# A change to a kernel

A Trainium2 kernel in raw Bass. Each change is traced through the code before it is run; then its result is given, and at the end why.

## The inputs

From the reference program:

~~~python
kernel_name = 'mk_gnn_ffn_d4_gnn_r32_7aec33'
~~~

The reference program's inputs, by name, type and shape:

~~~text
x: float32 [3125, 256]
src: int32 [53125]
dst: int32 [53125]
edge_attr_3: float32 [53125, 3]
edge_weight: float32 [53125]
L0_gnn_W_neigh: float32 [256, 256]
L0_gnn_W_self: float32 [256, 256]
L0_gnn_b_self: float32 [256]
L0_ffn_attention_mask: float32 [8, 1, 1, 128]
L0_ffn_wr: float32 [256, 1]
L0_ffn_br: float32 [1]
L0_ffn_w1: float32 [256, 1024]
L0_ffn_b1: float32 [1024]
L0_ffn_w2: float32 [1024, 256]
L0_ffn_b2: float32 [256]
L1_gnn_W: float32 [256, 256]
L1_gnn_a_src: float32 [8, 32]
L1_gnn_a_dst: float32 [8, 32]
L1_gnn_edge_W: float32 [256, 3]
L1_gnn_edge_b: float32 [256]
L1_gnn_bias: float32 [256]
L1_ffn_gate_w: float32 [256, 8]
L1_ffn_gate_b: float32 [8]
L1_ffn_w1: float32 [8, 256, 1024]
L1_ffn_b1: float32 [8, 1024]
L1_ffn_w2: float32 [8, 1024, 256]
L1_ffn_b2: float32 [8, 256]
L2_gnn_weight_l: float32 [256, 256]
L2_gnn_bias_l: float32 [256]
L2_gnn_weight_r: float32 [256, 256]
L2_gnn_bias_r: float32 [256]
L2_ffn_gamma: float32 [256]
L2_ffn_beta: float32 [256]
L2_ffn_Wr: float32 [256, 8]
L2_ffn_br: float32 [8]
L2_ffn_W1: float32 [8, 256, 512]
L2_ffn_b1: float32 [8, 512]
L2_ffn_W2: float32 [8, 512, 256]
L2_ffn_b2: float32 [8, 256]
L3_gnn_W1: float32 [256, 128]
L3_gnn_b1: float32 [128]
L3_gnn_W2: float32 [128, 256]
L3_gnn_b2: float32 [256]
L3_ffn_W1: float32 [256, 1024]
L3_ffn_b1: float32 [1024]
L3_ffn_Wg: float32 [1024, 8]
L3_ffn_bg: float32 [8]
L3_ffn_Wd: float32 [8, 1024, 256]
L3_ffn_bd: float32 [8, 256]
~~~

## The kernel

This version passes the check below. Parts that the changes do not touch are left out, as marked.

~~~python
import concourse.bass as bass
from concourse import mybir
from concourse.bass import ds
from contextlib import ExitStack
F32, I32, U32 = mybir.dt.float32, mybir.dt.int32, mybir.dt.uint32
ALU, ACT, AX = mybir.AluOpType, mybir.ActivationFunctionType, mybir.AxisListType
P = 128
NODES, D = 3125, 256
EDGES = 53125
NT = 26
ROWS = NT * P
FULL = NODES // P
REST = NODES - FULL * P
ET = 416
# ... lines 15 to 19 left out
LN_FIRST = 12
LANES = 4
BF16 = mybir.dt.bfloat16
ST = 25
# ... lines 24 to 31 left out
def tensors(nc, g, stack):
    def sb(name, shape, dt=F32):
        return stack.enter_context(nc.sbuf_tensor(g.tag + name, shape, dt))
    g.x = sb("x_nodes", [P, NT, D])
    g.xn = sb("xn_nodes", [P, NT, D])
# ... lines 37 to 48 left out
    g.eps = sb("eps", [P, 1])
    g.stats = sb("ln_stats", [P, NT, 6])
    g.mv = sb("ln_mean_var", [P, NT, 2])
    g.rstd = sb("ln_rstd", [P, NT])
# ... lines 53 to 57 left out
    g.weights = nc.dram_tensor("edge_weights", (CELLS * SRC, 1), F32).ap()
    g.weights_in = [nc.alloc_semaphore(f"weights_in{k}") for k in range(LANES)]
    g.ps = [stack.enter_context(nc.psum_tensor(f"bank{b}", [P, 512], F32)) for b in range(8)]
# ... lines 61 to 67 stand in the diff
        df = stack.enter_context(nc.sbuf_tensor(g.tag + "dst_f", [P, ET], F32))
        first = stack.enter_context(nc.sbuf_tensor(g.tag + "pair_first", [1, ET // 2, 2], F32))
        of_pair = lambda v: v.rearrange("o (p k) -> o p k", k=2)[:, :, 0:1]
        block = stack.enter_context(nc.Block(g.tag + "load_graph"))
        @block.sync
        def _(sp):
# ... lines 74 to 82 stand in the diff
            nc.gpsimd.iota(g.iota[:, :], [[1, 2 * P]], base=0, channel_multiplier=0,
                           allow_small_or_imprecise_dtypes=True).then_inc(consts, 1)
# ... lines 85 to 108 left out
        def _(pe):
            pe.wait_ge(win, 2)
            pe.wait_ge(consts, 7)
            nc.tensor.matmul(g.ps[0][:, 0:ET], g.ones[0:1, :], first[0:1, :, :].rearrange("o p k -> o (p k)"), start=True, stop=True).then_inc(win_sum, 1)
def landed(eng, lanes, t):
    eng.wait_ge(lanes[t % LANES], 16 * (t // LANES + 1))
def place_counts(nc, g, pool, lo, hi):
    for t in range(lo, hi):
        if t >= LANES:
            landed(pool, g.counts_in, t - LANES)
        nc.gpsimd.indirect_dma_start(g.counts, bass.IndirectOffsetOnAxis(ap=g.cell[:, t:t + 1].bitcast(U32), axis=0),
                                     g.repeats[:, t:t + 1], None).then_inc(g.counts_in[t % LANES], 16)
def place_weights(nc, g, pool, lo, hi):
    for t in range(lo, hi):
        if t >= LANES:
            landed(pool, g.weights_in, t - LANES)
        nc.gpsimd.indirect_dma_start(g.weights, bass.IndirectOffsetOnAxis(ap=g.share_cell[:, t:t + 1].bitcast(U32), axis=0),
                                     g.shares[:, t:t + 1], None).then_inc(g.weights_in[t % LANES], 16)
def place_weights_beside(nc, g, pool, lo, hi, signal, first, steps):
# ... lines 128 to 134 stand in the diff
        shift = stack.enter_context(nc.sbuf_tensor(g.tag + "ln_shift", [P, NT], F32))
        block = stack.enter_context(nc.Block(g.tag + "layer_norm"))
        halves, BY_ACT = ((0, LN_FIRST), (LN_FIRST, NT)), LN_FIRST + 4
        @block.vector
# ... lines 139 to 144 stand in the diff
                    nc.vector.bn_aggr(g.mv[:, t, :], g.stats[:, t, :]).then_inc(aggr, 1)
            def invert(h):
                lo, hi = halves[h]
                dve.wait_ge(root, h + 1)
# ... lines 149 to 160 left out
        def _(act):
# ... lines 162 to 172 left out
            act.wait_ge(shifted, 2)
            normalize(LN_FIRST, BY_ACT)
        @block.sync
# ... lines 176 to 187 stand in the diff
        nc.scalar.activation(idx[:, h * H:(h + 1) * H], g.srcc[:, ds(U * i + h * H, H)], ACT.Copy).then_inc(copied, 1)
def copy_next_indices(nc, g, act, i, h, idx, copied, used):
    act.wait_ge(used, U * i + (h + 2) * H)
    nc.scalar.activation(idx[:, (1 - h) * H:(2 - h) * H], g.srcc[:, ds(U * i + (h + 1) * H, H)], ACT.Copy).then_inc(copied, 1)
# ... lines 192 to 200 left out
def turn_sums(nc, g, name, chunks, den_t=None, den=None):
    with ExitStack() as stack:
        turned, back = nc.alloc_semaphore(g.tag + name + "_turned"), [nc.alloc_semaphore(g.tag + name + f"_back{k}") for k in range(2)]
        block = stack.enter_context(nc.Block(g.tag + name + "_turn_sums"))
# ... lines 205 to 216 left out
        def _(dve):
            for t in range(0, NT, 2):
                dve.wait_ge(turned, t + 1)
                last = nc.vector.tensor_copy(acc[:, t * W:(t + 1) * W], g.ps[t % 4][:, 0:W])
                if den is not None:
                    last = nc.vector.tensor_copy(den[:, t, :], g.ps[t % 4][:, W:W + HEADS])
                last.then_inc(back[0], 1)
            dve.wait_ge(back[0], NT // 2)
# ... lines 225 to 233 left out
def project(nc, g, name, weights, bias, width, stage, finish, chunks=2, meanwhile=None):
    K = len(weights)
    with ExitStack() as stack:
        sem = lambda n: nc.alloc_semaphore(g.tag + name + n)
        staged = [sem(f"_staged{k}") for k in range(K)]
        turned, lhs_ready, product, used = sem("_turned"), sem("_lhs_ready"), sem("_product"), sem("_used")
        rows = stack.enter_context(nc.sbuf_tensor(g.tag + name + "_rows", [P, 2, K, chunks * P], F32))
        lhs = stack.enter_context(nc.sbuf_tensor(g.tag + name + "_lhs", [P, 2, K * chunks * P], F32))
        block = stack.enter_context(nc.Block(g.tag + name))
# ... lines 243 to 248 left out
        def _(sp):
            if meanwhile is not None:
                meanwhile(sp)
        @block.gpsimd
        def _(pool):
            if any(who == "pool" for who, f in stage):
                with nc.gpsimd.Fori(0, NT // 2) as i:
                    for s in range(2):
                        staging(pool, "pool", 2 * i + s, s)
# ... lines 258 to 315 left out
def load_weights(nc, g, name, pairs):
    with ExitStack() as stack:
        loaded = nc.alloc_semaphore(g.tag + name + "_loaded")
        block = stack.enter_context(nc.Block(g.tag + name + "_load"))
        @block.sync
        def _(sp):
            for dst, src in pairs:
                sp.dma_start(dst, src).then_inc(loaded, 16)
            sp.wait_ge(loaded, 16 * len(pairs))
def loads(nc, g, name, pairs):
    loaded = nc.alloc_semaphore(g.tag + name + "_loaded")
    def run(sp):
        for dst, src in pairs:
            sp.dma_start(dst, src).then_inc(loaded, 16)
        sp.wait_ge(loaded, 16 * len(pairs))
    return run
def rows_in(w, c=P):
# ... lines 333 to 344 stand in the diff
NG0 = ET // G0
KEYS = 1
def layer0_sums(nc, g, a, table, w_self, b_self, inv):
    key_bytes = nc.dram_tensor("key_bytes", (3, ET * P), BF16).ap()
    with ExitStack() as stack:
        sem = lambda n: nc.alloc_semaphore(g.tag + "sum_" + n)
# ... lines 351 to 353 left out
        zeroed, weights_in, shared = sem("weights_zeroed"), sem("weights_in"), sem("shared")
        cleared, negated, far, hot, summed, added, rows_in_, row_key, stored, step, numbered, last_seen, lined, spread, ones_cast = (sem(n) for n in (
            "cleared", "negated", "far", "hot", "tile_summed", "tile_added", "rows_in", "row_key", "stored", "step", "numbered", "last_seen", "lined", "spread", "ones_cast"))
        matched, counted, turned, lifted, product, used, done = (sem(n) for n in (
            "matched", "counted", "turned", "lifted", "product", "used", "done"))
        zeros = sb("zeros", [P, SRC // 2])
# ... lines 360 to 370 left out
        block = stack.enter_context(nc.Block(g.tag + "sum_edges"))
# ... lines 372 to 400 left out
        def _(pool):
            nc.gpsimd.iota(own[:, :], [[1, ET]], base=NODES, channel_multiplier=0, allow_small_or_imprecise_dtypes=True).then_inc(numbered, 1)
            for t in range(ET):
                if t >= U:
                    pool.wait_ge(summed, (t - U) // 2 + 1)
                nc.gpsimd.indirect_dma_start(rows[:, t % U, :], None, table,
                                             bass.IndirectOffsetOnAxis(ap=g.srcc[:, t:t + 1].bitcast(U32), axis=0)).then_inc(gathered[t % U], 16)
# ... lines 408 to 597 left out
        product, added = nc.alloc_semaphore(g.tag + "nb_product"), nc.alloc_semaphore(g.tag + "nb_added")
        block = stack.enter_context(nc.Block(g.tag + "neighbours"))
        @block.tensor
        def _(pe):
            for t in range(NT):
                if t >= 8:
                    pe.wait_ge(added, t - 7)
                for c in range(2):
                    last = nc.tensor.matmul(g.ps[t % 8][:, 0:D], g.acct[:, c, t * P:(t + 1) * P], w_neigh[:, c, :], start=(c == 0), stop=(c == 1))
                last.then_inc(product, 1)
        @block.vector
        def _(dve):
            for t in range(NT):
                dve.wait_ge(product, t + 1)
                nc.vector.scalar_tensor_tensor(out=g.x[:, t, :], in0=g.ps[t % 8][:, 0:D], scalar=inv[:, t:t + 1], in1=g.x[:, t, :],
                                               op0=ALU.mult, op1=ALU.add).then_inc(added, 1)
            dve.wait_ge(added, NT)
class NormTurn:
    def __init__(self, nc, g, name, stack, xnt):
        self.nc, self.g, self.xnt = nc, g, xnt
        self.stat, self.aggr, self.root, self.inv, self.shifted, self.by_act, self.by_dve, self.turned, self.placed = (nc.alloc_semaphore(g.tag + name + n) for n in (
            "_stat", "_aggr", "_root", "_inv", "_shifted", "_by_act", "_by_dve", "_turned", "_placed"))
        self.shift = stack.enter_context(nc.sbuf_tensor(g.tag + name + "_shift", [P, NT], F32))
        self.halves = ((0, LN_FIRST), (LN_FIRST, NT))
        self.bank = lambda t: g.ps[6 + t % 2][:, 0:D]
    def normed(self, eng, t):
        if t < LN_FIRST:
            eng.wait_ge(self.by_act, t + 1)
        else:
            eng.wait_ge(self.by_dve, t - LN_FIRST + 1)
# ... lines 628 to 649 left out
    def vector(self, dve):
# ... lines 651 to 668 left out
        dve.wait_ge(self.inv, 2)
        for t in range(LN_FIRST, NT):
            nc.vector.tensor_scalar(g.xn[:, t, :], g.x[:, t, :], g.mv[:, t, 0:1], g.rstd[:, t:t + 1],
                                    ALU.subtract, ALU.mult).then_inc(self.by_dve, 1)
# ... lines 673 to 680 stand in the diff
def layer0_ffn(nc, g, a, table):
    scratch = nc.dram_tensor("score_scratch", (ROWS,), F32).ap()
    with ExitStack() as stack:
        sb = lambda n, s: stack.enter_context(nc.sbuf_tensor(g.tag + n, s, F32))
        wr, br = sb("wr_rows", [P, D]), sb("br", [P, 1])
        w1, b1, w2, b2 = sb("l0_w1", [P, 2, H0]), sb("l0_b1", [P, H0 // P]), sb("l0_w2", [P, H0 // P, D]), sb("l0_b2", [P, D])
        scores, gate, srow, xnt = sb("scores", [P, NT]), sb("gate", [P, NT]), sb("score_row", [P, ROWS]), g.acct
        weights = [(wr[:, :], across(a.l0f_wr)), (br[:, :], across(a.l0f_br)), (w1[:, :, :], rows_in(a.l0f_w1)),
                   (b1[:, :], a.l0f_b1_cols), (w2[:, :, :], rows_in(a.l0f_w2)), (b2[:, :], a.l0f_b2.to_broadcast([P, D]))]
        G = 2 * P
        NF = H0 // P
# ... lines 692 to 697 left out
            before = s2.enter_context(nc.sbuf_tensor(g.tag + "before", [P, P], F32))
# ... lines 699 to 701 left out
            loaded, front = sem("loaded"), NormTurn(nc, g, "mod_front", s2, xnt)
# ... lines 703 to 713 left out
            def _(sp):
                for dst, src in weights:
                    sp.dma_start(dst, src).then_inc(loaded, 16)
                sp.wait_ge(copied, 1)
                sp.dma_start(scratch.rearrange("(t p) -> t p", p=P), score_rows[:, :]).then_inc(stored, 16)
                sp.wait_ge(stored, 16)
                sp.dma_start(srow[:, :], across(scratch)).then_inc(across_in, 16)
# ... lines 721 to 837 left out
        alpha, bias = sb("alpha", [P, ET, HEADS]), sb("bias", [P, D])
        dst = g.acc[:, :, :].rearrange("p t d -> p (t d)")[:, 0:CE + 2].bitcast(I32)
# ... lines 840 to 854 left out
            stat, aggr, root, inv, shifted, by_dve, by_act = (sem(n) for n in ("stat", "aggr", "root", "inv", "shifted", "normed_dve", "normed_act"))
# ... lines 856 to 1024 left out
        sem = lambda n: nc.alloc_semaphore(g.tag + "s_" + n)
# ... lines 1026 to 1032 left out
        dst, onehot_t = sb("dst_across", [P, PARTS, Q * P], I32), sb("onehot_t", [P, 4, 2, P])
# ... lines 1034 to 1037 left out
        block = stack.enter_context(nc.Block(g.tag + "edge_scores"))
        hflat = hs[:, :, :].rearrange("p t d -> p (t d)")
        @block.gpsimd
        def _(pool):
            for t in range(ET):
                if t >= U and t % Q == 0:
                    pool.wait_ge(put[t // Q % PARTS], 16 * (t // U))
                nc.gpsimd.indirect_dma_start(rows[:, t % U, :], None, htable,
                                             bass.IndirectOffsetOnAxis(ap=g.srcc[:, t:t + 1].bitcast(U32), axis=0)).then_inc(gathered[t % U], 16)
# ... lines 1047 to 1092 left out
        def _(act):
            for t in range(ET):
                act.wait_ge(encoded, t + 1)
                if t >= 4:
                    act.wait_ge(mixed, t - 3)
                nc.scalar.activation(enc[:, t % 4, :], g.ps[t % 4][:, 0:D], ACT.Relu).then_inc(relued, 1)
# ... lines 1099 to 1154 left out
        sem = lambda n: nc.alloc_semaphore(g.tag + "m_" + n)
# ... lines 1156 to 1162 left out
        dist, same, before = sb("dist", [P, P], I32), sb("same_head", [P, P], I32), sb("chunk_mask", [P, 2, P])
        cand, cand2, carry, same_f, dist_f = sb("cand", [P, 2, P]), sb("cand2", [P, 2, P]), sb("carry", [P, 2]), sb("same_f", [P, P]), sb("dist_f", [P, P])
        goes_on = sb("goes_on", [P, 2, P])
        block = stack.enter_context(nc.Block(g.tag + "edge_softmax"))
# ... lines 1167 to 1170 left out
        def _(pool):
            nc.gpsimd.iota(dist[:, :], [[-1, P]], base=0, channel_multiplier=1).then_inc(diff, 1)
            place_weights(nc, g, pool, PLACED[2], PLACED[3])
# ... lines 1174 to 1221 left out
            def done(ins):
                count[0] += 1
                ins.then_inc(step, 1)
                dve.wait_ge(step, count[0])
# ... lines 1226 to 1287 left out
def weighted_sum(nc, g, kept, weight, bias):
    with ExitStack() as stack:
        sem = lambda n: nc.alloc_semaphore(g.tag + "w_" + n)
        sb = lambda n, s, d=F32: stack.enter_context(nc.sbuf_tensor(g.tag + "w_" + n, s, d))
        loaded = [sem(f"loaded{k}") for k in range(RG)]
        weighed, summed, added, cleared, negated, far, hot, blank, zeroed, biased, turned, raised = (sem(n) for n in (
            "weighed", "summed", "added", "cleared", "negated", "far", "hot", "blank", "counts_zeroed", "biased", "turned", "raised"))
        rows, part = sb("rows", [P, RG, Q, D]), sb("part", [P, 4, 2, D])
        onehot, dist, minus_local = sb("onehot", [P, 4, 3 * P]), sb("dist", [P, 2, 3 * P]), sb("minus_local", [P, ET])
        PAIRS = ET // 2
        sums = lambda p: g.ps[p % 4][:, :].rearrange("p (c n) -> p c n", c=2)
        no_edges = sb("no_edges", [P, CELLS], BF16)
        block = stack.enter_context(nc.Block(g.tag + "weighted_sum"))
# ... lines 1301 to 1313 left out
        def _(pool):
# ... lines 1315 to 1321 stand in the diff
                pe.wait_ge(hot, p + 1)
                if p >= 4:
                    pe.wait_ge(added, p - 3)
                pe.wait_ge(weighed, p + 1)
# ... lines 1326 to 1388 left out
E = 8
class Route:
    pass
def route(nc, g, name, logits, picks, capacity, slots, r, src, table, place=None):
    with ExitStack() as stack:
        sem = lambda n: nc.alloc_semaphore(g.tag + name + n)
        sb = lambda n, s, d=F32: stack.enter_context(nc.sbuf_tensor(g.tag + name + n, s, d))
        step, masks, counted, shifted, expd, table_stored, sorted_hot, scaled_hot, inverted = (sem(n) for n in (
            "_step", "_masks", "_counted", "_shifted", "_exp", "_table_stored", "_sorted_hot", "_scaled_hot", "_inverted"))
        T, S = r.tiles, 5 if r.weighs else 2
        room = g.acct[:, :, :].rearrange("p c n -> p (c n)").bitcast(BF16)
        piece = lambda k, lo, w: room[:, (k * (P + S * T) + lo) * NT:(k * (P + S * T) + lo + w) * NT].rearrange("p (t n) -> p t n", t=NT)
# ... lines 1401 to 1410 left out
        zeros, ni, nf, ends = sb("_zeros", [P, NT]), sb("_ni", [P, E], I32), sb("_nf", [P, E]), sb("_ends", [P, E])
        start, rowf, flag, start_row, tile_no, owner = sb("_start", [P, E]), sb("_rowf", [P, NT]), sb("_flag", [P, NT]), sb("_start_row", [P, NT]), sb("_tile_no", [1, 64]), sb("_owner", [1, 64])
        expt, z = sb("_expt", wide), sb("_z", [P, NT])
        block = stack.enter_context(nc.Block(g.tag + name))
# ... lines 1415 to 1417 left out
        def _(sp):
            sp.dma_start(table.rearrange("(t p) d -> p t d", p=P), src[:, :, :]).then_inc(table_stored, 16)
            sp.wait_ge(table_stored, 16)
# ... lines 1421 to 1457 left out
            def done(ins):
                count[0] += 1
                ins.then_inc(step, 1)
                dve.wait_ge(step, count[0])
# ... lines 1462 to 1562 left out
def new_route(nc, g, stack, name, picks, rows, weighs=False):
# ... lines 1564 to 1567 left out
    r.take, r.put, r.slot_weight = sb("_take", [P, rows // P], I32), sb("_put", [P, rows // P], I32), sb("_slot_weight", [P, rows // P])
    r.back = nc.dram_tensor(g.tag + name + "_back", (picks * ROWS + rows, D), F32).ap()
    return r
def clear_tiles(r, zeros):
    by_tile = r.back[0:ROWS, :].rearrange("(t p) d -> p t d", p=P)
    return [(by_tile[:, lo:min(lo + 8, NT), :], zeros.rearrange("p (t d) -> p t d", d=D)[:, 0:min(8, NT - lo), :]) for lo in range(0, NT, 8)]
def clear_pads(r, picks, zeros):
    return [(r.back[k * ROWS + lo:k * ROWS + hi, :], zeros[0:hi - lo, :]) for k in range(picks) for lo, hi in ((NODES, (FULL + 1) * P), ((FULL + 1) * P, ROWS))]
def take_rows(nc, r, table, rows, t):
# ... lines 1577 to 1594 stand in the diff
            for c, (lo, hi) in enumerate(chunks):
                dve.wait_ge(back_in[c], 16 * picks)
# ... lines 1597 to 1608 left out
def norm_gate(nc, g, name, wg, pairs, bias, logits, out, zeros, clears, gamma=None, beta=None, g_cols=None, b_cols=None, start=None, place=None):
# ... lines 1610 to 1612 left out
        sem = lambda n: nc.alloc_semaphore(g.tag + name + n)
        loaded, zero, cleared = sem("_loaded"), sem("_zero"), sem("_cleared")
        stat, aggr, root, inv, shifted, normed, scaled, widened = (sem(n) for n in (
            "_stat", "_aggr", "_root", "_inv", "_shifted", "_normed", "_scaled", "_widened"))
        turned, placed, product, lined, back, folded, summed, finished = (sem(n) for n in (
            "_turned", "_placed", "_product", "_lined", "_back", "_folded", "_summed", "_finished"))
        sb = lambda n, sh: stack.enter_context(nc.sbuf_tensor(g.tag + name + n, sh, F32))
        shift, line, small = sb("_shift", [P, NT]), sb("_line", [E, 2, 512]), sb("_small", [P, 2 * E])
# ... lines 1621 to 1779 left out
CAP, SLOTS, H1 = -(-5 * NODES // (4 * E)), 512, 1024
FILLED = CAP + CAP % 2
def layer1_ffn(nc, g, a, table):
    with ExitStack() as stack:
        sb = lambda n, s, d=F32: stack.enter_context(nc.sbuf_tensor(g.tag + n, s, d))
        wg, bg, logits = sb("gate_w", [P, 2, E]), sb("gate_b", [1, E]), sb("logits", [P, NT, E])
        r = new_route(nc, g, stack, "sw", 1, E * SLOTS, weighs=True)
# ... lines 1787 to 1794 stand in the diff
            sb2 = lambda n, s: s2.enter_context(nc.sbuf_tensor(g.tag + "e_" + n, s, F32))
            loaded = [sem(f"loaded{s}") for s in range(2)]
            stored = [sem(f"stored{s}") for s in range(2)]
# ... lines 1798 to 1804 stand in the diff
            block = s2.enter_context(nc.Block(g.tag + "experts"))
# ... lines 1806 to 1880 left out
            def _(dve):
# ... lines 1882 to 1887 left out
                def done(ins):
                    step[0] += 1
                    ins.then_inc(masked, 1)
                    dve.wait_ge(masked, step[0])
                for e in range(E):
                    s = e % 2
# ... lines 1894 to 1912 stand in the diff
                    for n in range(NR):
# ... lines 1914 to 1927 stand in the diff
        collect_rows(nc, g, "sw", r, 1, [g.acc])
H2 = 512
T2 = (2 * NODES + E * (P - 1)) // P
T2 += T2 % 2
def layer2_ffn(nc, g, a, table):
    with ExitStack() as stack:
# ... lines 1934 to 1942 left out
        with ExitStack() as s2:
            sb2 = lambda n, s: s2.enter_context(nc.sbuf_tensor(g.tag + n, s, F32))
            gamma, beta, wr, br, logits = sb2("gamma", [P, D]), sb2("beta", [P, D]), sb2("wr", [P, 2, E]), sb2("br", [1, E]), sb2("logits", [P, NT, E])
            g_cols, b_cols = sb2("gamma_cols", [P, 2]), sb2("beta_cols", [P, 2])
            ready = nc.alloc_semaphore(g.tag + "mo_weights_loaded")
            held = weights + [(b1, across(a.l2f_b1)), (b2, across(a.l2f_b2))]
            def load_experts(sp):
                for dst, src in held:
                    sp.dma_start(dst, src).then_inc(ready, 16)
# ... lines 1952 to 1958 stand in the diff
            IN, OUT = 8, 4
            loaded = [sem(f"loaded{s}") for s in range(IN)]
            stored = [sem(f"stored{s}") for s in range(OUT)]
            turned, xt_ready, hidden, biased, active, turned_h, ht_ready, product, copied = (sem(n) for n in (
# ... lines 1963 to 1967 left out
            def _(pool):
                for t in range(IN):
                    take_rows(nc, r, table, rows[:, t, :], t).then_inc(loaded[t], 16)
                for t in range(T2):
                    pool.wait_ge(copied, t + 1)
# ... lines 1973 to 1978 stand in the diff
            @block.tensor
# ... lines 1980 to 2087 left out
def layer3_ffn(nc, g, a, table):
    NF = H3 // P
    with ExitStack() as stack:
# ... lines 2091 to 2116 left out
                def _(pool):
                    nc.gpsimd.memset(zeros[:, :], 0.0).then_inc(blank, 1)
# ... lines 2119 to 2206 left out
        with ExitStack() as s2:
# ... lines 2208 to 2289 left out
            def _(pool):
                for t in range(IN):
                    take_rows(nc, r, table, rows[:, t, :], t).then_inc(loaded[t], 16)
                for t in range(T3):
                    pool.wait_ge(copied, t + 3)
                    put_rows(nc, r, y[:, t % OUT, :], t).then_inc(stored[t % OUT], 16)
                    if t + IN < T3:
# ... lines 2297 to 2304 stand in the diff
    with ExitStack() as stack:
# ... lines 2306 to 2313 stand in the diff
        first = a.dst_row[1:1 + ET * P].rearrange("(t n) -> t n", n=P)[:, 0:2]
        rest = NODES - whole * P
# ... lines 2316 to 2334 stand in the diff
            pool.wait_ge(numbered, 1)
            nc.gpsimd.iota(idx[0:rest, 0, :], [[0, 2]], base=whole * P, channel_multiplier=1).then_inc(numbered, 1)
            pool.wait_ge(stored, 16)
            pool.wait_ge(listed, 16 * (WT - whole))
# ... lines 2339 to 2349 stand in the diff
                    rows = g.xn[:, s, c * P:(c + 1) * P] if s < whole else extra[:, s - whole, c * P:(c + 1) * P]
                    for j in range(4):
                        if h == 1 and s == 0:
                            pe.wait_ge(lifted, 4 * c + j + 1)
                        last = nc.tensor.matmul(g.ps[4 * c + j][:, 0:w], rows, weights[:, i % S, j * w:(j + 1) * w], start=(s == 0), stop=(s == WT - 1))
                        if s == WT - 1 and not (c == 1 and j == 3):
                            last.then_inc(done, 1)
# ... lines 2357 to 2362 stand in the diff
                        act.wait_ge(done, 7 * h + b + 1)
                    else:
                        act.wait_ge(used, WT * (h + 1))
                    at = h * half + b % 4 * w
# ... lines 2367 to 2372 stand in the diff
            dve.wait_ge(biased, 2)
def layer2_sums(nc, g, wl, wr):
    with ExitStack() as stack:
        turned, placed, product, added = (nc.alloc_semaphore(g.tag + "o_" + n) for n in ("turned", "placed", "product", "added"))
        xnt = stack.enter_context(nc.sbuf_tensor(g.tag + "o_xnt", [P, 4, 2, P], F32))
        block = stack.enter_context(nc.Block(g.tag + "layer2_sums"))
# ... lines 2379 to 2385 stand in the diff
                if t >= 4:
# ... lines 2387 to 2405 left out
        def _(act):
            for t in range(ST):
                act.wait_ge(turned, t + 1)
                if t >= 4:
                    act.wait_ge(product, t - 3)
                nc.scalar.activation(xnt[:, t % 4, :, :], g.ps[t % 4][:, 0:D].rearrange("p (c n) -> p c n", c=2), ACT.Copy).then_inc(placed, 1)
        @block.vector
        def _(dve):
            for t in range(ST):
                dve.wait_ge(product, t + 1)
                nc.vector.tensor_tensor(g.x[:, t, :], g.x[:, t, :], g.ps[4 + t % 4][:, 0:D], ALU.add).then_inc(added, 1)
            dve.wait_ge(added, ST)
def layer2_gnn(nc, g, a, table):
# ... lines 2419 to 2427 stand in the diff
    return nc.scalar.activation(parts[:, 0, lo:hi], values[:, lo:hi], ACT.Copy)
# ... lines 2429 to 2434 left out
class Front:
    def __init__(self, nc, g, a, stack, k):
# ... lines 2437 to 2585 left out
    def __init__(self, nc, g, stack, k):
        sem = lambda n: nc.alloc_semaphore(g.tag + "mid_" + n)
        self.nc, self.g, self.k = nc, g, k
        self.turned, self.added, self.scaled, self.shifted, self.relued, self.high, self.rested, self.middle, self.low = (sem(n) for n in (
            "turned", "added", "scaled", "shifted", "relued", "high", "rested", "middle", "low"))
        self.rest = k.out[:, 0:8 * C3].rearrange("p (s d) -> p s d", s=2)
        self.span = lambda b: (4 * b * C3, min(4 * b + 4, ST) * C3)
        self.owners_ready, self.owners_count = None, 0
# ... lines 2594 to 2721 left out
        def _(pool):
            lead.gpsimd(pool)
# ... lines 2724 to 2736 left out
def layer3_gnn(nc, g, a, table):
    with ExitStack() as stack:
# ... lines 2739 to 2749 left out
        with ExitStack() as s2:
            product, placed = nc.alloc_semaphore(g.tag + "end_product"), nc.alloc_semaphore(g.tag + "end_placed")
            block = s2.enter_context(nc.Block(g.tag + "gcn_end"))
            @block.tensor
            def _(pe):
                for t in range(ST):
                    if t >= 8:
                        pe.wait_ge(placed, t - 7)
                    nc.tensor.matmul(g.ps[t % 8][:, 0:D], out[:, t * P:(t + 1) * P], w2[:, :], start=True, stop=True).then_inc(product, 1)
            @block.vector
            def _(dve):
                for t in range(ST):
                    dve.wait_ge(product, t + 1)
# ... lines 2763 to 2777 stand in the diff
    with ExitStack() as stack:
# ... lines 2779 to 2791 stand in the diff
    v = {k: _np.asarray(x) for k, x in inputs.items()}
    pad = _np.full(ET * P - EDGES, 3199, _np.int32)
# ... lines 2794 to 2835 left out
~~~

## The check

Each version is built for the chip and then run in the instruction-level simulator with its race detector on. The run must end, and the outputs must be finite and agree with the reference within bounds. A version can fail by a data race, a semaphore race, a deadlock, NaN or inf, wrong values, a read of memory that it has not written, or a refusal by the build. The simulator fills memory that was never written with NaN and refuses most reads of bytes that still belong to an earlier tile.

## Change 1, to the kernel above

~~~diff
--- before.py
+++ after.py
@@ -61,7 +61,9 @@
 def load_graph(nc, g, a):
     with ExitStack() as stack:
         sem = lambda n: nc.alloc_semaphore(g.tag + n)
-        x_cleared, x_loaded, idx_loaded = sem("x_cleared"), sem("x_loaded"), sem("idx_loaded")
+        x_cleared, idx_loaded = sem("x_cleared"), sem("idx_loaded")
+        g.x_cuts = (0, 6, LN_FIRST, FULL)
+        g.x_in = [sem(f"x_in{k}") for k in range(3)]
         consts, ident0, win = sem("consts"), sem("ident_cleared"), sem("win_ready")
         win_sum, step = sem("win_sum"), sem("window_step")
         wi = stack.enter_context(nc.sbuf_tensor(g.tag + "window_tile", [1, ET], I32))
@@ -74,9 +76,9 @@
             sp.dma_start(g.dstc[:, :], a.dst_cols).then_inc(idx_loaded, 16)
             sp.dma_start(g.srcc[:, 0:ET], a.src_cols).then_inc(idx_loaded, 16)
             sp.wait_ge(x_cleared, 1)
-            sp.dma_start(g.x[:, 0:FULL, :], a.x[0:FULL * P, :].rearrange("(t p) d -> p t d", p=P)).then_inc(x_loaded, 16)
-            sp.dma_start(g.x[0:REST, FULL, :], a.x[FULL * P:NODES, :]).then_inc(x_loaded, 16)
-            sp.wait_ge(x_loaded, 32)
+            for lo, hi, piece in zip(g.x_cuts, g.x_cuts[1:], g.x_in):
+                sp.dma_start(g.x[:, lo:hi, :], a.x[lo * P:hi * P, :].rearrange("(t p) d -> p t d", p=P)).then_inc(piece, 16)
+            sp.dma_start(g.x[0:REST, FULL, :], a.x[FULL * P:NODES, :]).then_inc(g.x_in[-1], 16)
         @block.gpsimd
         def _(pool):
             nc.gpsimd.memset(g.ident[:, :], 0.0).then_inc(ident0, 1)
@@ -128,7 +130,7 @@
     for t in range(lo, hi):
         pool.wait_ge(signal, first + (t - lo) * steps // (hi - lo))
         place_weights(nc, g, pool, t, t + 1)
-def layer_norm(nc, g, table, meanwhile=None):
+def layer_norm(nc, g, table, meanwhile=None, arrived=None):
     with ExitStack() as stack:
         sem = lambda n: nc.alloc_semaphore(g.tag + n)
         stat, aggr, root, inv, shifted, normed, scaled, stored = (sem("ln_" + n) for n in ("stat", "aggr", "root", "inv", "shifted", "normed", "scaled", "stored"))
@@ -139,6 +141,8 @@
         def _(dve):
             def statistics(lo, hi):
                 for t in range(lo, hi):
+                    if arrived is not None:
+                        arrived(dve, t)
                     nc.vector.bn_stats(g.stats[:, t, :], g.x[:, t, :]).then_inc(stat, 1)
                 dve.wait_ge(stat, hi)
                 for t in range(lo, hi):
@@ -176,12 +180,14 @@
         def _(sp):
             if meanwhile is not None:
                 meanwhile(sp)
-            sp.wait_ge(normed, NT - BY_ACT)
-            sp.wait_ge(scaled, BY_ACT)
-            if table is None:
-                return
-            sp.dma_start(table.rearrange("(t p) d -> p t d", p=P), g.xn[:, :, :]).then_inc(stored, 16)
-            sp.wait_ge(stored, 16)
+            by_tile = table.rearrange("(t p) d -> p t d", p=P)
+            pieces = ((0, 6), (6, LN_FIRST), (LN_FIRST, 21), (21, NT))
+            for lo, hi in pieces:
+                sp.wait_ge(scaled, min(hi, BY_ACT))
+                if hi > BY_ACT:
+                    sp.wait_ge(normed, hi - BY_ACT)
+                sp.dma_start(by_tile[:, lo:hi, :], g.xn[:, lo:hi, :]).then_inc(stored, 16)
+            sp.wait_ge(stored, 16 * len(pieces))
 def copy_indices(nc, g, act, i, idx, copied, used):
     for h in range(2):
         act.wait_ge(used, U * i + (h + 1) * H)
@@ -333,12 +339,18 @@
     return w.rearrange("(c p) n -> p c n", p=c)
 def across(v):
     return v.rearrange("(o n) -> o n", o=1).to_broadcast([P, v.shape[0]])
+def x_arrived(g):
+    def wait(dve, t):
+        for lo, hi, piece in zip(g.x_cuts, g.x_cuts[1:], g.x_in):
+            if t == lo:
+                dve.wait_ge(piece, 32 if hi == FULL else 16)
+    return wait
 def layer0_gnn(nc, g, a, table):
     with ExitStack() as stack:
         sb = lambda n, s: stack.enter_context(nc.sbuf_tensor(g.tag + n, s, F32))
         w_self, w_neigh, b_self, inv = sb("w_self", [P, 2, D]), sb("w_neigh", [P, 2, D]), sb("b_self", [1, D]), sb("inv_deg", [P, NT])
         layer_norm(nc, g, table, loads(nc, g, "l0g", [(w_self[:, :, :], rows_in(a.l0g_w_self_t)), (w_neigh[:, :, :], rows_in(a.l0g_w_neigh_t)),
-                                                      (b_self[:, :], a.l0g_b_self)]))
+                                                      (b_self[:, :], a.l0g_b_self)]), x_arrived(g))
         layer0_sums(nc, g, a, table, w_self, b_self, inv)
         layer0_neighbours(nc, g, w_neigh, inv)
 G0 = 8
@@ -673,8 +685,8 @@
     def place(self, dve, t):
         dve.wait_ge(self.turned, t + 1)
         self.nc.vector.tensor_copy(self.xnt[:, :, t * P:(t + 1) * P], self.bank(t).rearrange("p (c n) -> p c n", c=2)).then_inc(self.placed, 1)
-PLACED = (20, 130, 160, 250)
-COUNTED = (20, 40, 130, 360, 390)
+PLACED = (20, 150, 186, 222, 370, 386, 402)
+COUNTED = (105, 337, 371, 381)
 KEEP = max(1, int(0.5 * NODES)) - 1
 H0 = 1024
 NEG = -3.0e38
@@ -1315,7 +1327,7 @@
             nc.gpsimd.memset(no_edges[:, :], 0.0).then_inc(blank, 1)
             for t in range(ST):
                 nc.gpsimd.tensor_tensor(g.x[:, t, :], g.x[:, t, :], bias[:, :], ALU.add).then_inc(biased, 1)
-            place_weights_beside(nc, g, pool, PLACED[3], ET, summed, 1, PAIRS)
+            place_weights_beside(nc, g, pool, PLACED[3], PLACED[4], summed, 1, PAIRS)
         @block.tensor
         def _(pe):
             for p in range(PAIRS):
@@ -1577,18 +1589,27 @@
     return nc.gpsimd.indirect_dma_start(rows, None, table, bass.IndirectOffsetOnAxis(ap=r.take[:, t:t + 1].bitcast(U32), axis=0))
 def put_rows(nc, r, y, t):
     return nc.gpsimd.indirect_dma_start(r.back, bass.IndirectOffsetOnAxis(ap=r.put[:, t:t + 1].bitcast(U32), axis=0), y, None)
-def collect_rows(nc, g, name, r, picks, held):
+def collect_rows(nc, g, name, r, picks, held, out=None):
     G = 4
     with ExitStack() as stack:
         sem = lambda n: nc.alloc_semaphore(g.tag + name + n)
         chunks = [(lo, min(lo + G, NT)) for lo in range(0, NT, G)]
-        back_in, added = [sem(f"_back_in{c}") for c in range(len(chunks))], sem("_added")
+        back_in, added, out_stored = [sem(f"_back_in{c}") for c in range(len(chunks))], sem("_added"), sem("_out_stored")
         block = stack.enter_context(nc.Block(g.tag + name + "_collect"))
         @block.sync
         def _(sp):
             for c, (lo, hi) in enumerate(chunks):
                 for k in range(picks):
                     sp.dma_start(held[k][:, lo:hi, :], r.back[k * ROWS + lo * P:k * ROWS + hi * P, :].rearrange("(t p) d -> p t d", p=P)).then_inc(back_in[c], 16)
+            if out is None:
+                return
+            for lo, hi in chunks:
+                sp.wait_ge(added, min(hi, ST))
+                full = min(hi, FULL)
+                if full > lo:
+                    sp.dma_start(out[lo * P:full * P, :].rearrange("(t p) d -> p t d", p=P), g.x[:, lo:full, :]).then_inc(out_stored, 16)
+            sp.dma_start(out[FULL * P:NODES, :], g.x[0:REST, FULL, :]).then_inc(out_stored, 16)
+            sp.wait_ge(out_stored, 16 * (FULL // G + 1))
         @block.vector
         def _(dve):
             n = 0
@@ -1787,8 +1808,8 @@
         with ExitStack() as s2:
             zeros = s2.enter_context(nc.sbuf_tensor(g.tag + "zero_rows", [P, 8 * D], F32))
             norm_gate(nc, g, "sw_gate", wg, [(wg[:, :, :], rows_in(a.l1f_gate_w)), (bg[:, :], a.l1f_gate_b)], bg[0:1, :], logits, g.xn,
-                      zeros[:, :], clear_tiles(r, zeros[:, :]), place=lambda pool: place_counts(nc, g, pool, 0, COUNTED[0]))
-        route(nc, g, "sw_route", logits, 1, CAP, SLOTS, r, g.xn, table, lambda pool: place_counts(nc, g, pool, COUNTED[0], COUNTED[1]))
+                      zeros[:, :], clear_tiles(r, zeros[:, :]), place=lambda pool: place_weights(nc, g, pool, PLACED[4], PLACED[5]))
+        route(nc, g, "sw_route", logits, 1, CAP, SLOTS, r, g.xn, table, lambda pool: place_weights(nc, g, pool, PLACED[5], PLACED[6]))
         NF, NR = H1 // P, SLOTS // P
         with ExitStack() as s2:
             sem = lambda n: nc.alloc_semaphore(g.tag + "e_" + n)
@@ -1798,7 +1819,7 @@
             taken = [sem(f"taken{s}") for s in range(2)]
             turned, xt_ready, hidden, active, product, copied, weighed, masked, guarded, capped, unfilled = (
                 sem(n) for n in ("turned", "xt_ready", "hidden", "active", "product", "copied", "weighed", "masked", "guarded", "capped", "unfilled"))
-            mask, caps = s2.enter_context(nc.sbuf_tensor(g.tag + "e_mask", [P, NR * D], mybir.dt.uint8)), sb2("caps", [P, 3])
+            mask, caps = s2.enter_context(nc.sbuf_tensor(g.tag + "e_mask", [P, D], mybir.dt.uint8)), sb2("caps", [P, 3])
             BIGGEST = 3.4028234663852886e38
             w1, w2, b1, b2 = sb2("w1", [P, 2, 2, H1]), sb2("w2", [P, 2, NF, D]), sb2("b1", [P, 2, NF]), sb2("b2", [P, 2, D])
             rows, xt, ht, y = sb2("rows", [P, 2, NR, D]), sb2("xt", [P, 2, SLOTS]), sb2("ht", [P, NF, SLOTS]), sb2("y", [P, 2, NR, D])
@@ -1894,19 +1915,19 @@
                     if e >= 2:
                         dve.wait_ge(stored[s], 16 * NR * (e // 2))
                     for n in range(NR):
+                        v = y[:, s, n, :]
                         dve.wait_ge(product, NR * e + n + 2 * NR + 1)
-                        nc.vector.tensor_tensor(y[:, s, n, :], g.ps[6 + n % 2][:, 0:D], b2[:, s, :], ALU.add).then_inc(copied, 1)
+                        nc.vector.tensor_tensor(v, g.ps[6 + n % 2][:, 0:D], b2[:, s, :], ALU.add).then_inc(copied, 1)
                         dve.wait_ge(copied, NR * e + n + 3)
-                        nc.vector.tensor_scalar(y[:, s, n, :], y[:, s, n, :], r.slot_weight[:, e * NR + n:e * NR + n + 1], None, ALU.mult).then_inc(weighed, 1)
-                    dve.wait_ge(weighed, NR * (e + 1))
-                    v = y[:, s, :, :].rearrange("p n d -> p (n d)")
-                    cap = lambda k: caps[:, k:k + 1].to_broadcast([P, NR * D])
-                    for k, (op, limit) in enumerate(((ALU.is_gt, BIGGEST), (ALU.is_lt, -BIGGEST))):
-                        done(nc.vector.tensor_scalar(mask[:, :], v, limit, None, op))
-                        done(nc.vector.copy_predicated(v, mask[:, :], cap(k)))
-                    done(nc.vector.tensor_tensor(mask[:, :], v, v, ALU.not_equal))
-                    nc.vector.copy_predicated(v, mask[:, :], cap(2)).then_inc(guarded, 1)
-                    dve.wait_ge(guarded, e + 1)
+                        nc.vector.tensor_scalar(v, v, r.slot_weight[:, e * NR + n:e * NR + n + 1], None, ALU.mult).then_inc(weighed, 1)
+                        dve.wait_ge(weighed, NR * e + n + 1)
+                        cap = lambda k: caps[:, k:k + 1].to_broadcast([P, D])
+                        for k, (op, limit) in enumerate(((ALU.is_gt, BIGGEST), (ALU.is_lt, -BIGGEST))):
+                            done(nc.vector.tensor_scalar(mask[:, :], v, limit, None, op))
+                            done(nc.vector.copy_predicated(v, mask[:, :], cap(k)))
+                        done(nc.vector.tensor_tensor(mask[:, :], v, v, ALU.not_equal))
+                        nc.vector.copy_predicated(v, mask[:, :], cap(2)).then_inc(guarded, 1)
+                        dve.wait_ge(guarded, NR * e + n + 1)
             @block.gpsimd
             def _(pool):
                 def take(e):
@@ -1914,14 +1935,16 @@
                         take_rows(nc, r, table, rows[:, e % 2, n, :], e * NR + n).then_inc(taken[e % 2], 16)
                 take(0)
                 take(1)
-                first_of = lambda e: COUNTED[1] + (COUNTED[2] - COUNTED[1]) * e // E
+                first_of = lambda e: COUNTED[0] * e // E
+                left_of = lambda e: PLACED[6] + (ET - PLACED[6]) * min(e, 2) // 2
                 for e in range(E):
                     if e + 2 < E:
                         pool.wait_ge(turned, 2 * (e + 1))
                         take(e + 2)
+                    place_weights(nc, g, pool, left_of(e), left_of(e + 1))
                     place_counts(nc, g, pool, first_of(e), first_of(e + 1))
-                    pool.wait_ge(guarded, e + 1)
                     for n in range(NR):
+                        pool.wait_ge(guarded, NR * e + n + 1)
                         put_rows(nc, r, y[:, e % 2, n, :], e * NR + n).then_inc(stored[e % 2], 16)
                 for s in range(2):
                     pool.wait_ge(stored[s], 16 * NR * (E // 2))
@@ -1952,7 +1975,7 @@
             norm_gate(nc, g, "mo_gate", wr, [(wr[:, :, :], rows_in(a.l2f_wr)), (br[:, :], a.l2f_br), (g_cols[:, :], a.l2f_gamma_cols), (b_cols[:, :], a.l2f_beta_cols),
                                              (gamma[:, :], across(a.l2f_gamma)), (beta[:, :], across(a.l2f_beta))], br[0:1, :], logits, g.acc,
                       flat[:, E * (H2 + D):E * (H2 + D) + D], clear_pads(r, 2, flat[:, E * (H2 + D):E * (H2 + D) + D]), gamma, beta, g_cols, b_cols, load_experts,
-                      lambda pool: place_counts(nc, g, pool, COUNTED[4], ET))
+                      lambda pool: place_counts(nc, g, pool, COUNTED[2], COUNTED[3]))
             route(nc, g, "mo_route", logits, 2, None, None, r, g.acc, table)
         with ExitStack() as s2:
             sem = lambda n: nc.alloc_semaphore(g.tag + "e_" + n)
@@ -1973,6 +1996,8 @@
                     put_rows(nc, r, y[:, t % OUT, :], t).then_inc(stored[t % OUT], 16)
                     if t + IN < T2:
                         take_rows(nc, r, table, rows[:, t % IN, :], t + IN).then_inc(loaded[t % IN], 16)
+                    if COUNTED[3] <= COUNTED[3] + t - 4 < ET:
+                        place_counts(nc, g, pool, COUNTED[3] + t - 4, COUNTED[3] + t - 3)
                 for s in range(OUT):
                     pool.wait_ge(stored[s], 16 * ((T2 - 1 - s) // OUT + 1))
             PAIRS = T2 // 2
@@ -2297,8 +2322,44 @@
                         take_rows(nc, r, table, rows[:, t % IN, :], t + IN).then_inc(loaded[t % IN], 16)
                 for s in range(OUT):
                     pool.wait_ge(stored[s], 16 * (T3 // OUT))
-        collect_rows(nc, g, "top", r, 1, [g.xn])
-def weighted_products(nc, g, a, table, bias):
+        collect_rows(nc, g, "top", r, 1, [g.xn], g.out)
+class StepNorm:
+    def __init__(self, nc, g, name, stack, cuts):
+        self.nc, self.g, self.cuts = nc, g, cuts
+        self.stat, self.aggr, self.root, self.inv, self.shifted, self.by_act, self.by_dve = (nc.alloc_semaphore(g.tag + name + n) for n in (
+            "_stat", "_aggr", "_root", "_inv", "_shifted", "_by_act", "_by_dve"))
+        self.shift = stack.enter_context(nc.sbuf_tensor(g.tag + name + "_shift", [P, NT], F32))
+        self.BY_ACT = cuts[-2] + 4
+    def normed(self, eng, t):
+        if t < self.BY_ACT:
+            eng.wait_ge(self.by_act, t + 1)
+        else:
+            eng.wait_ge(self.by_dve, t - self.BY_ACT + 1)
+    def scalar(self, act):
+        nc, g = self.nc, self.g
+        for h, (lo, hi) in enumerate(zip(self.cuts, self.cuts[1:])):
+            act.wait_ge(self.aggr, hi)
+            nc.scalar.activation(g.rstd[:, lo:hi], g.mv[:, lo:hi, 1], ACT.Sqrt, bias=g.eps[:, 0:1]).then_inc(self.root, 1)
+            act.wait_ge(self.shifted, h + 1)
+            for t in range(lo, min(hi, self.BY_ACT)):
+                nc.scalar.activation(g.xn[:, t, :], g.x[:, t, :], ACT.Identity, bias=self.shift[:, t:t + 1], scale=g.rstd[:, t:t + 1]).then_inc(self.by_act, 1)
+    def vector(self, dve):
+        nc, g = self.nc, self.g
+        for h, (lo, hi) in enumerate(zip(self.cuts, self.cuts[1:])):
+            for t in range(lo, hi):
+                nc.vector.bn_stats(g.stats[:, t, :], g.x[:, t, :]).then_inc(self.stat, 1)
+            dve.wait_ge(self.stat, hi)
+            for t in range(lo, hi):
+                nc.vector.bn_aggr(g.mv[:, t, :], g.stats[:, t, :]).then_inc(self.aggr, 1)
+            dve.wait_ge(self.root, h + 1)
+            nc.vector.reciprocal(g.rstd[:, lo:hi], g.rstd[:, lo:hi]).then_inc(self.inv, 1)
+            dve.wait_ge(self.inv, h + 1)
+            nc.vector.scalar_tensor_tensor(out=self.shift[:, lo:hi], in0=g.mv[:, lo:hi, 0], scalar=-1.0, in1=g.rstd[:, lo:hi],
+                                           op0=ALU.mult, op1=ALU.mult).then_inc(self.shifted, 1)
+        for t in range(self.BY_ACT, NT):
+            nc.vector.tensor_scalar(g.xn[:, t, :], g.x[:, t, :], g.mv[:, t, 0:1], g.rstd[:, t:t + 1],
+                                    ALU.subtract, ALU.mult).then_inc(self.by_dve, 1)
+def weighted_products(nc, g, a, table, bias, pairs):
     S, w = 6, -(-NODES // 8)
     half = 4 * w
     whole = NODES // P
@@ -2306,8 +2367,9 @@
         sem = lambda n: nc.alloc_semaphore(g.tag + "b_" + n)
         sb = lambda n, s, d=F32: stack.enter_context(nc.sbuf_tensor(g.tag + "b_" + n, s, d))
         loaded = [sem(f"loaded{k}") for k in range(S)]
-        stored, listed, fetched, used, done, lifted, numbered, biased = (sem(n) for n in (
-            "rows_stored", "listed", "fetched", "used", "done", "lifted", "numbered", "biased"))
+        stored, listed, fetched, used, done, lifted, numbered, biased, held = (sem(n) for n in (
+            "rows_stored", "listed", "fetched", "used", "done", "lifted", "numbered", "biased", "held"))
+        norm = StepNorm(nc, g, "l2_norm", stack, (0, 4, LN_FIRST, NT))
         weights, extra, idx = sb("weights", [P, S, half]), sb("extra", [P, WT - whole, D]), sb("idx", [P, WT - whole, 2], I32)
         block = stack.enter_context(nc.Block(g.tag + "weighted_products"))
         by_row = g.weights.rearrange("(r n) o -> r (n o)", n=SRC)
@@ -2316,19 +2378,28 @@
         order = [(h, s) for h in range(2) for s in range(WT)]
         @block.sync
         def _(sp):
-            sp.dma_start(table.rearrange("(t p) d -> p t d", p=P), g.xn[:, :, :]).then_inc(stored, 16)
+            def load(i):
+                h, s = order[i]
+                sp.dma_start(weights[:, i % S, :], by_row[s * P:(s + 1) * P, h * half:(h + 1) * half]).then_inc(loaded[i % S], 16)
+            for lane in g.weights_in:
+                sp.wait_ge(lane, 16 * (ET // LANES))
+            for i in range(S):
+                load(i)
+            for dst, src in pairs:
+                sp.dma_start(dst, src).then_inc(held, 16)
             sp.wait_ge(numbered, 2)
             sp.dma_start(idx[rest:P, 0, :], first[0:P - rest, :]).then_inc(listed, 16)
             for k in range(1, WT - whole):
                 lo = P - rest + (k - 1) * P
                 n = min(P, ET - lo)
                 sp.dma_start(idx[0:n, k, :], first[lo:lo + n, :]).then_inc(listed, 16)
-            for lane in g.weights_in:
-                sp.wait_ge(lane, 16 * (ET // LANES))
-            for i, (h, s) in enumerate(order):
-                if i >= S:
-                    sp.wait_ge(used, i - S + 1)
-                sp.dma_start(weights[:, i % S, :], by_row[s * P:(s + 1) * P, h * half:(h + 1) * half]).then_inc(loaded[i % S], 16)
+            norm.normed(sp, norm.BY_ACT - 1)
+            norm.normed(sp, NT - 1)
+            sp.dma_start(table.rearrange("(t p) d -> p t d", p=P), g.xn[:, :, :]).then_inc(stored, 16)
+            for i in range(S, len(order)):
+                sp.wait_ge(used, i - S + 1)
+                load(i)
+            sp.wait_ge(held, 16 * len(pairs))
         @block.gpsimd
         def _(pool):
             nc.gpsimd.memset(idx[:, :, :], 0).then_inc(numbered, 1)
@@ -2339,11 +2410,13 @@
             for k in range(WT - whole):
                 nc.gpsimd.indirect_dma_start(extra[:, k, :], None, table,
                                              bass.IndirectOffsetOnAxis(ap=idx[:, k, 0:1].bitcast(U32), axis=0)).then_inc(fetched, 16)
-            place_counts(nc, g, pool, COUNTED[2], COUNTED[3])
+            place_counts(nc, g, pool, COUNTED[0], COUNTED[1])
         @block.tensor
         def _(pe):
             for i, (h, s) in enumerate(order):
                 pe.wait_ge(loaded[i % S], 16 * (i // S + 1))
+                if h == 0 and s < whole:
+                    norm.normed(pe, s)
                 if i == whole:
                     pe.wait_ge(fetched, 16 * (WT - whole))
                 for c in range(2):
@@ -2357,6 +2430,7 @@
                 last.then_inc(used, 1)
         @block.scalar
         def _(act):
+            norm.scalar(act)
             for h in range(2):
                 for b in range(8):
                     if b < 7:
@@ -2367,6 +2441,10 @@
                     nc.scalar.activation(g.acct[:, b // 4, at:at + w], g.ps[b][:, 0:w], ACT.Copy).then_inc(lifted, 1)
         @block.vector
         def _(dve):
+            norm.vector(dve)
+            norm.normed(dve, norm.BY_ACT - 1)
+            norm.normed(dve, NT - 1)
+            dve.wait_ge(held, 16 * len(pairs))
             nc.vector.tensor_tensor(bias[:, 0, :], bias[:, 0, :], bias[:, 1, :], ALU.add).then_inc(biased, 1)
             dve.wait_ge(biased, 1)
             nc.vector.tensor_tensor(g.x[:, 0:ST, :], g.x[:, 0:ST, :], bias[:, 0, :].unsqueeze(1).to_broadcast([P, ST, D]), ALU.add).then_inc(biased, 1)
@@ -2379,7 +2457,7 @@
         AHEAD = 3
         @block.gpsimd
         def _(pool):
-            place_counts(nc, g, pool, COUNTED[3], COUNTED[4])
+            place_counts(nc, g, pool, COUNTED[1], COUNTED[2])
         @block.tensor
         def _(pe):
             def turn(t):
@@ -2419,9 +2497,9 @@
     with ExitStack() as stack:
         sb = lambda n, s: stack.enter_context(nc.sbuf_tensor(g.tag + n, s, F32))
         wl, wr, bias = sb("wl", [P, 2, D]), sb("wr", [P, 2, D]), sb("bias", [P, 2, D])
-        layer_norm(nc, g, None, loads(nc, g, "l2g", [(wl[:, :, :], rows_in(a.l2g_w_l)), (wr[:, :, :], rows_in(a.l2g_w_r)),
-                                    (bias[:, 0, :], a.l2g_b_l.to_broadcast([P, D])), (bias[:, 1, :], a.l2g_b_r.to_broadcast([P, D]))]))
-        weighted_products(nc, g, a, table, bias)
+        pairs = [(wl[:, :, :], rows_in(a.l2g_w_l)), (wr[:, :, :], rows_in(a.l2g_w_r)),
+                 (bias[:, 0, :], a.l2g_b_l.to_broadcast([P, D])), (bias[:, 1, :], a.l2g_b_r.to_broadcast([P, D]))]
+        weighted_products(nc, g, a, table, bias, pairs)
         layer2_sums(nc, g, wl, wr)
 C3 = 128
 def cut_high(nc, parts, values, lo, hi):
@@ -2763,15 +2841,6 @@
                     nc.vector.scalar_tensor_tensor(out=g.x[:, t, :], in0=g.ps[t % 8][:, 0:D], scalar=dinv[:, t:t + 1], in1=g.x[:, t, :],
                                                    op0=ALU.mult, op1=ALU.add).then_inc(placed, 1)
                 dve.wait_ge(placed, ST)
-def store_out(nc, g, src, out):
-    with ExitStack() as stack:
-        stored = nc.alloc_semaphore("out_stored")
-        block = stack.enter_context(nc.Block("store_out"))
-        @block.sync
-        def _(sp):
-            sp.dma_start(out[0:FULL * P, :].rearrange("(t p) d -> p t d", p=P), src[:, 0:FULL, :]).then_inc(stored, 16)
-            sp.dma_start(out[FULL * P:NODES, :], src[0:REST, FULL, :]).then_inc(stored, 16)
-            sp.wait_ge(stored, 32)
 def build(nc, a, out, stages):
     g = Core()
     g.tag = ""
@@ -2779,13 +2848,13 @@
         tensors(nc, g, stack)
         table = nc.dram_tensor("xn_rows", (ROWS, D), F32).ap()
         load_graph(nc, g, a)
+        g.out = out
         for s in stages:
             g.tag = s.__name__ + "_"
             held = nc.snapshot_sems()
             s(nc, g, a, table)
             nc.clear_and_free_semaphores(nc.allocated_since(held))
             nc.all_engine_barrier()
-        store_out(nc, g, g.x, out)
 def _layout(inputs):
     import numpy as _np
     n = lambda v: _np.ascontiguousarray(_np.asarray(v))
~~~

### Trace

1. The hunks, in order.
- `load_graph`: `x_loaded` becomes `g.x_in[0..2]`, cuts (0, 6, 12, 24); the sync engine's wait of 32 is gone.
- `layer_norm`: an `arrived` hook before `bn_stats`; the table store in four pieces on `stored`; the `table is None` exit is gone.
- `x_arrived` is new, passed by `layer0_gnn`.
- `PLACED` and `COUNTED` get new values; the placing calls in `weighted_sum`, `layer1_ffn`, `layer2_ffn`, `weighted_products` and `layer2_sums` get new bounds.
- `collect_rows`: optional `out`, semaphore `_out_stored`; `store_out` goes.
- Experts: `mask` shrinks to [P, D]; `guarded` counts per tile, not per expert.
- `StepNorm` runs inside `weighted_products`, with `held` for `pairs`; the first six weight loads move ahead of the row store.

2. Input load. Can a tile be read before it lands? Pieces 0 and 1 add 16 each. Piece 2 adds 16 for tiles 12..23, and the `g.x[0:REST, FULL, :]` copy adds 16 to the same `g.x_in[-1]`, so 32. The hook waits 16 at t=0, 16 at t=6 and 32 at t=12. The Trainium skill warns that with two DMAs on one semaphore only the full total means landed; 32 is the total. Tile 25 and the pad rows of tile 24 come from the clear, which `sp.wait_ge(x_cleared, 1)` puts before the DMAs. ScalarE takes its x through the statistics chain on VectorE, so the wait carries over.

3. Table store. `BY_ACT` is 16.
- (0,6) waits `scaled` 6.
- (6,12) waits 12.
- (12,21) waits `scaled` 16 and `normed` 5, tiles 16..20.
- (21,26) waits `normed` 10.
The last printed call is `normalize(LN_FIRST, BY_ACT)`; the earlier half's lines are left out, but the old total of `scaled` was `BY_ACT`, one per tile. ScalarE and VectorE queues are strict FIFO by the skill, so counts follow tile order. The end waits 64, four DMAs. The one printed caller with `None`, in `layer2_gnn`, is removed.

4. Placement coverage. Weights: `edge_softmax` has 186..221, `weighted_sum` 222..369, the gate 370..385, the route 386..401. `left_of` is 402, 409, 416, 416, so experts 0 and 1 do 402..415 and the rest nothing. Spans below 186 use `PLACED` in lines left out. `place_weights_beside` needs at most 1 + 147*208//148 = 207 of `PAIRS` = 208 sums, so it finishes. Every t >= 4 waits for t-4 on its own lane, so one DMA per lane is in flight. `weighted_products` waits 16*104 on all four lanes before its first read of `by_row`.

5. Counts: the experts do 0..104, `weighted_products` 105..336, `layer2_sums` 337..370, the gate 371..380. In the expert loop t=4 gives 381 and t=38 gives 415; t=39 gives 416 and the test fails. T2 is 7266//128 = 56, so all 35 fit and 416 are placed. Could `g.shares` or `g.share_cell` be overwritten before the later calls? Their allocation is left out; no printed line writes them after use.

6. Experts. Is the single `mask` overwritten while read? For n: `tensor_scalar` writes `v`, `wait_ge(weighed, NR*e+n+1)`; each compare and copy goes through `done`, which waits `masked`; the last copy increments `guarded` and VectorE waits `NR*e+n+1`. First trip 1, e=3 n=2 gives 15, last 32. The next compare starts only after that. `mask`, `v` and `cap` are all [P, 256]. The pool waits the same number before each `put_rows`. Y slot reuse stays behind `stored[s]` at 16*NR*(e//2). TensorE's release through `copied` is still one per tile, and no new wait of VectorE depends on the pool's placing except the old `stored`.

7. `collect_rows` with `out`. Seven chunks: six full ones store tiles 0..23; chunk (24,26) has full = 24, not above lo, so no DMA. The REST copy makes seven; the wait is 16*(6+1) = 112. The waits on `added` are 4, 8, ..., 24, 25. The increments are in lines left out; one per tile up to ST with one pick satisfies 25. The REST store follows the 25 wait, after tile 24's add. `g.out` is set before the stages.

8. `StepNorm`, cuts (0, 4, 12, 26), `BY_ACT` 16.
- VectorE h=0: four `bn_stats`, `stat` >= 4, four `bn_aggr`, then waits `root` 1.
- ScalarE waits `aggr` 4, square root on rstd[0:4], `root` 1, then waits `shifted` 1.
- VectorE inverts, waits `inv` 1, writes shift, `shifted` 1. ScalarE writes xn 0..3, `by_act` 4.
- h=1 runs at 12 and 2, h=2 at 26 and 3, with tiles 12..15 to `by_act` 16.
- VectorE then writes 16..25, `by_dve` 10; rstd is covered by `inv` 3 and mv by `root` 3.
No cycle appears: ScalarE waits only VectorE in this phase, and the reverse waits concern earlier work.

9. New readers in `weighted_products`. TensorE calls `norm.normed(pe, s)` for s < 24 in h=0: s=0 needs `by_act` 1, s=15 needs 16, s=16 needs `by_dve` 1, s=23 needs 8. In h=1 these are already met. Sync waits 16 and 10 before storing the whole xn, so tiles 24 and 25 are covered. Can sync stall TensorE for ever? It loads six slots first, then waits on `numbered` (pool, unconditional) and the norm, which needs no matmul; then `used` frees slots. `fetched` needs `stored` and `listed`, both issued before the loads of i >= 6. The pool's counts come after the fetches.

10. The bias add rewrites `g.x[:, 0:ST]` on VectorE while ScalarE reads x. It is preceded by `normed(dve, 15)` and `normed(dve, 25)`, so every read and every xn write is over. `dve.wait_ge(held, 64)` covers both bias rows; sync waits 64 before the block ends, which covers wl and wr for `layer2_sums`. SBUF grows by 104 bytes for shift there.

11. Weighing. No printed line leaves a wait short, a byte unordered or a cycle. The riskiest new access is the in-place bias add against ScalarE's reads of x, closed by `norm.normed(dve, norm.BY_ACT - 1)`. Remaining doubt sits in unprinted lines: the `added` increments and the storage of `g.shares`. The forecast is a pass.

Verdict before the run: it passes the check (chance of passing: 82 in 100).

### Result

The version passed the check. It also gave the right result on a Trainium2 chip.

## Why change 1 passed

A near version failed with a data race:

~~~text
RaceCondition: Single-core race (core 0)
WRITE(x_nodes) without proper synchronization with prior op READ(x_nodes) which is Activation instruction #2054, but this WRITE is only synchronized with Activation instructions through #2053.
Prior Instruction I-40161 : ACT Activation wait:S[layer2_gnn_l2_norm_shifted]>=3 out=[dt.float32@xn_nodes_set+3072:[[6656, 128], [1, 256]]] in=[dt.float32@x_nodes_set+3072:[[6656, 128], [1, 256]], dt.float32@layer2_gnn_l2_norm_shift_set+12:[[26, 128], [1, 1]], dt.float32@ln_rstd_set+12:[[26, 128], [1, 1]], 0] func=ActivationFunctionType.Identity  update:S[layer2_gnn_l2_norm_by_act]++1
[cut]
~~~

From that version to this one:

~~~diff
--- before.py
+++ after.py
@@ -2443,4 +2443,6 @@
         def _(dve):
             norm.vector(dve)
+            norm.normed(dve, norm.BY_ACT - 1)
+            norm.normed(dve, NT - 1)
             dve.wait_ge(held, 16 * len(pairs))
             nc.vector.tensor_tensor(bias[:, 0, :], bias[:, 0, :], bias[:, 1, :], ALU.add).then_inc(biased, 1)
~~~

The place that could most easily have broken is the in-place bias add in `weighted_products`, which rewrites `g.x[:, 0:ST, :]`. `norm.scalar(act)` now reads `g.x` on ScalarE in the same block.

The last wait that `norm.vector(dve)` makes on ScalarE is `dve.wait_ge(self.root, h + 1)` at 3. That covers ScalarE's work up to the third square root, so the reads of tiles 0 to 11 are ordered. Tiles 12 to 15 are normalized after it, once `shifted` reaches 3, and only `by_act` counts them.

`norm.normed(dve, norm.BY_ACT - 1)` waits for `by_act` 16 and closes this. `norm.normed(dve, NT - 1)` waits for `by_dve` 10, VectorE's own tiles 16 to 25.

The near version lacks both lines. Its message names I-40161, which waits for `shifted` 3 and reads `x_nodes` from element 3072, that is 12 x 256, so tile 12. The write is ordered only through Activation #2053, likely that square root; the named read is #2054. The message as printed does not name the writing instruction; in this block the bias add is the only write of `g.x`, and the two added waits stand before it on VectorE.

The rule, from the message and the code, is that a write needs a wait covering the other engine's last read of those bytes when both stand in one block with no barrier between.

The trace in hindsight. The forecast was right. Step 10 decided it: it singled out the bias add against ScalarE's reads of x and quoted the two calls that order it, and step 8's count of `by_act` 16 supports it. Steps 2 (the clear), 3 (the earlier half's normalizing), 5 (storage of `g.shares`) and 7 (the `added` increments) rested on left-out lines. The pass settles those for the simulator: no deadlock, race or wrong value came of them; the right result on the chip is separate evidence.

To carry over. When a normalization that reads a buffer on another engine is moved into a block that later rewrites that buffer in place, check that the rewriting engine has a wait covering the last read, not only a wait for an earlier count such as `root`.
